# A change to a kernel

A Trainium2 kernel in raw Bass. Each change is traced through the code before it is run; then its result is given, and at the end why.

## The inputs

The reference program's inputs, by name, type and shape:

~~~text
x: float32 [64, 64, 128]
ctx_1024: float32 [64, 64, 128]
mask_BxS2_fk1: float32 [64, 64]
mask_BxS2_ik0: int32 [64, 64]
L0_xattn_Wq: float32 [128, 1024]
L0_xattn_Wk: float32 [128, 1024]
L0_xattn_Wv: float32 [128, 1024]
L0_xattn_Wo: float32 [1024, 128]
L0_ffn_rW1: float32 [128, 512]
L0_ffn_rb1: float32 [512]
L0_ffn_rW2: float32 [512, 512]
L0_ffn_rb2: float32 [512]
L0_ffn_rW3: float32 [512, 8]
L0_ffn_rb3: float32 [8]
L0_ffn_eW1: float32 [8, 128, 512]
L0_ffn_eb1: float32 [8, 512]
L0_ffn_eW2: float32 [8, 512, 128]
L0_ffn_eb2: float32 [8, 128]
L1_xattn_q_w: float32 [128, 128]
L1_xattn_q_b: float32 [128]
L1_xattn_k_w: float32 [128, 128]
L1_xattn_k_b: float32 [128]
L1_xattn_v_w: float32 [128, 128]
L1_xattn_v_b: float32 [128]
L1_ffn_kernel: bfloat16 [128, 128]
L1_ffn_input_scale: float32 [1]
L1_ffn_kernel_scale: float32 [1]
L1_ffn_bias: bfloat16 [128]
L2_xattn_Wq: float32 [128, 128]
L2_xattn_bq: float32 [128]
L2_xattn_Wk: float32 [128, 128]
L2_xattn_bk: float32 [128]
L2_xattn_Wv: float32 [128, 128]
L2_xattn_bv: float32 [128]
L2_xattn_Wo: float32 [128, 128]
L2_xattn_bo: float32 [128]
L2_ffn_router_w: float32 [8, 128]
L2_ffn_w1: float32 [8, 512, 128]
L2_ffn_b1: float32 [8, 512]
L2_ffn_w2: float32 [8, 128, 512]
L2_ffn_b2: float32 [8, 128]
L3_xattn_q_w: float32 [128, 128]
L3_xattn_q_b: float32 [128]
L3_xattn_k_w: float32 [128, 128]
L3_xattn_k_b: float32 [128]
L3_xattn_v_w: float32 [128, 128]
L3_xattn_v_b: float32 [128]
L3_xattn_o_w: float32 [128, 128]
L3_xattn_o_b: float32 [128]
L3_ffn_router_w: float32 [8, 128]
L3_ffn_experts_bias: float32 [8]
L3_ffn_w1: float32 [8, 128, 256]
L3_ffn_w3: float32 [8, 128, 256]
L3_ffn_w2: float32 [8, 256, 128]
L3_ffn_sw1: float32 [1, 128, 256]
L3_ffn_sw3: float32 [1, 128, 256]
L3_ffn_sw2: float32 [1, 256, 128]
~~~

## The kernel

This version passes the check below. Parts that the changes do not touch are left out, as marked.

~~~python
import itertools
from contextlib import ExitStack
import numpy as np
import concourse.bass as bass
from concourse import mybir
F32 = mybir.dt.float32
F32R = mybir.dt.float32r
BF16 = mybir.dt.bfloat16
U32 = mybir.dt.uint32
I32 = mybir.dt.int32
ALU = mybir.AluOpType
ACT = mybir.ActivationFunctionType
AX = mybir.AxisListType.X
P = 128
SEQ = 64
# ... lines 16 to 18 left out
HEADS = 16
PAIRS = HEADS // 2
# ... lines 21 to 67 left out
    def at(self, k, c):
        rest = k * self.off + c
        if self.i is None:
            return rest
        by = self.i * (self.stride * k)
        return by + rest if rest >= 0 else by - (-rest)
    def inside(self, n):
        return self.i is not None or 0 <= self.off < n
# ... lines 76 to 86 left out
    at = u.at(k, c)
# ... lines 88 to 93 left out
        self.banks = stack.enter_context(nc.psum_tensor("banks", [P, 8 * 512], F32))
        self.bank = [self.banks[:, 512 * n:512 * n + 512] for n in range(8)]
# ... lines 96 to 109 left out
    def sem(self, name):
        return self.stack.enter_context(self.nc.semaphore(name))
# ... lines 112 to 175 left out
def normalize(core, u, out, rstd, sem, k=1, c=0):
    at = u.at(k, c)
# ... lines 178 to 182 left out
def allocate(core, names, stack=None):
    for group in names:
        core.groups[group] = GROUPS[group]
        core.loaded[group] = core.sem("loaded_" + group)
        core.loads[group] = DMA_INC * len(GROUPS[group])
# ... lines 188 to 208 left out
    part = X_PIECES[n]
# ... lines 210 to 220 left out
def wide_attention(core, later):
    nc, args, w = core.nc, core.args, core.w
    hd = 64
    scale = hd ** -0.5
# ... lines 225 to 227 left out
    with ExitStack() as stack:
        sb = lambda name, shape, dt=F32: core.sb("wide_" + name, shape, dt, stack)
        sem = lambda name: core.stage_sem("wide_" + name)
# ... lines 231 to 242 left out
        probs_t, heads_t = (w[name][:].rearrange("p (f t) -> p f t", f=PAIRS) for name in ("wide_wq", "wide_wv"))
        probs = [sb("probs0", [P, PAIRS, 2, SEQ])[:], sb("probs1", [P, PAIRS, 2, SEQ])[:], w["wide_wk"][:].rearrange("p (f h k) -> p f h k", f=PAIRS, h=2)]
# ... lines 245 to 255 left out
        scored, topped, shifted, exped, masked = sem("scored"), sem("topped"), sem("shifted"), sem("exped"), sem("masked")
        summed, safe, inverted = sem("summed"), sem("safe"), sem("inverted")
        normed, pt_made, pt_taken, headed = sem("normed"), sem("pt_made"), sem("pt_taken"), sem("headed")
# ... lines 259 to 270 left out
        inside = lambda j: 0 <= j < TILES
# ... lines 272 to 274 left out
        with nc.Block() as block:
# ... lines 276 to 311 left out
            def _(pool):
                for s in range(TILES + LAG):
# ... lines 314 to 319 left out
                    if inside(b):
                        keys = key_mask[b // GROUP % MASKS][:].unsqueeze(2).to_broadcast([P, GROUP, 2, SEQ])
                        for h2 in range(2):
                            pool.wait_ge(exped, 2 * b + 1 + h2)
                            pool.sem_inc(settled, 1)
                            some = probs[b % KEPT][:, :, h2].rearrange("p (t f) k -> p t f k", f=2)
# ... lines 326 to 342 left out
            def _(dve):
# ... lines 344 to 392 left out
                for s in range(TILES + LAG):
# ... lines 394 to 402 left out
                    if inside(b):
                        dve.wait_ge(scored, b + 1)
                        for h2 in range(2):
                            nc.vector.tensor_reduce(top[:, h2], by_pair(s_bank[h2]), AX, ALU.max).then_inc(topped, 1)
                        if b >= KEPT:
                            dve.wait_ge(pt_made, 2 * (b - KEPT) + 2)
                        for h2 in range(2):
                            dve.wait_ge(topped, 2 * b + 1 + h2)
                            nc.vector.tensor_tensor(probs[b % KEPT][:, :, h2], by_pair(s_bank[h2]),
                                                    top[:, h2].unsqueeze(2).to_broadcast([P, PAIRS, SEQ]), ALU.subtract
                                                    ).then_inc(shifted, 1)
                    between(s, 2)
                    if inside(c):
                        dve.wait_ge(masked, 2 * c + 2)
                        by_head = probs[c % KEPT].rearrange("p f h k -> p (f h) k")
# ... lines 418 to 454 left out
            def _(act):
                arrived(core, act, "wide_q")
                nc.scalar.copy(wq_high[:], w["wide_wq"][:]).then_inc(split_high, 1)
                act.wait_ge(query_ready, 2)
                for s in range(TILES + LAG):
# ... lines 460 to 465 left out
                    if starts_group(s):
                        for t in range(GROUP):
                            ins = nc.scalar.activation(xhat[:, t], core.x[:, s + t], ACT.Identity,
                                                       bias=query_shift[:, s + t:s + t + 1], scale=query_scale[:, s + t:s + t + 1])
                        ins.then_inc(xhat_ready, 1)
                    if s == 0:
                        arrived(core, act, "wide_k")
                        nc.scalar.copy(wk_high[:], w["wide_wk"][:]).then_inc(split_high, 1)
                    if inside(d):
                        for n in range(2):
# ... lines 476 to 481 left out
                            nc.scalar.copy(heads_t[:, :, half(n)], by_pair(o_bank[n])).then_inc(ht_taken, 1)
                    if inside(e):
# ... lines 484 to 488 left out
                        nc.scalar.copy(probs_t[:, 0:4].rearrange("p f t -> p (f t)"), t_bank[:]).then_inc(pt_taken, 1)
                    if inside(c):
                        for n in range(2):
                            act.wait_ge(v_made, 2 * c + 1 + n)
                            nc.scalar.copy(v[c // 2 % 2][:, n, 2 * (c % 2):2 * (c % 2) + 2].rearrange("p t d -> p (t d)"), p_bank[n][:]
                                           ).then_inc(v_taken, 1)
                    if inside(e):
                        act.wait_ge(pt_made, 2 * e + 2)
                        nc.scalar.copy(probs_t[:, 4:8].rearrange("p f t -> p (f t)"), t_bank[:]).then_inc(pt_taken, 1)
                    if inside(p):
                        for n in range(2):
                            act.wait_ge(q_made, 2 * p + 1 + n)
                            nc.scalar.copy(q_t[p % 2][:, n], p_bank[n][:]).then_inc(q_taken, 1)
                    if inside(b):
                        for h2 in range(2):
                            act.wait_ge(shifted, 2 * b + 1 + h2)
                            nc.scalar.activation(probs[b % KEPT][:, :, h2], probs[b % KEPT][:, :, h2], ACT.Exp, scale=scale
                                                 ).then_inc(exped, 1)
                    if starts_group(s):
                        act.wait_ge(xt_made, g + 1)
                        nc.scalar.copy(x_high[:], t_bank[:]).then_inc(high_taken, 1)
# ... lines 510 to 513 left out
                        nc.scalar.copy(ctx_high[g % SLOTS][:, 0:TOK], ctx[g % SLOTS][:])
                        nc.scalar.copy(ctx_high[g % SLOTS][:, TOK:], ctx[g % SLOTS][:, 0:SEQ]).then_inc(ctx_high_ready, 1)
                    if s == TILES - 2:
                        arrived(core, act, "moe0")
                        nc.scalar.copy(core.rw1_high[:], w["moe0_rw1"][:]).then_inc(router_high, 1)
                    if s == TILES + LAG - 1:
                        act.wait_ge(next_turned, 1)
                        nc.scalar.copy(core.x_high[:], t_bank[:]).then_inc(next_high, 1)
                    if s == 1:
                        arrived(core, act, "wide_v")
                        nc.scalar.copy(wv_high[:], w["wide_wv"][:]).then_inc(split_high, 1)
            @block.tensor
            def _(pe):
# ... lines 527 to 534 left out
                def turn(e, n):
                    for k in range(4):
                        ins = nc.tensor.transpose(t_bank[:, k * P:(k + 1) * P],
                                                  probs[e % KEPT][:, 4 * n + k].rearrange("p h k -> p (h k)"), w["ident"][:])
# ... lines 539 to 557 left out
                for s in range(TILES + LAG):
                    p, b, c, e, d = stages(s)
                    if inside(b):
                        pe.wait_ge(q_taken, 2 * b + 2)
                        pe.wait_ge(k_taken, 2 * b + 2)
                        if b >= 1:
                            pe.wait_ge(shifted, 2 * b)
# ... lines 565 to 574 left out
                        ins.then_inc(scored, 1)
                    if inside(e):
# ... lines 577 to 579 left out
                        if e >= 1:
                            pe.wait_ge(pt_taken, 2 * e)
# ... lines 582 to 585 left out
                    if inside(e):
                        pe.wait_ge(pt_taken, 2 * e + 1)
# ... lines 588 to 620 left out
                    if starts_group(s):
                        g = s // GROUP
                        pe.wait_ge(xhat_ready, g + 1)
                        if inside(e):
                            pe.wait_ge(pt_taken, 2 * e + 2)
# ... lines 626 to 630 left out
                    if inside(e):
                        pe.wait_ge(pt_taken, 2 * e + 2)
# ... lines 633 to 636 left out
                        for t in range(GROUP):
                            for f in range(2):
                                for h2 in range(2):
                                    for n in range(2):
# ... lines 641 to 643 left out
                                        ins = nc.tensor.matmul(o_bank[n][half(h2), m * SEQ:(m + 1) * SEQ],
                                                               v[e // 2 % 2][rows, h2, block_of, at:at + hd],
                                                               probs_t[rows, m, half(n)], start=True, stop=True)
# ... lines 647 to 658 left out
    at = u.at(2, 0)
    span = slice(at, at + 2) if isinstance(at, int) else bass.ds(at, 2)
    return buffer[:, span, :]
def narrow_attention(core, name, over_keys, masked_keys, later=(), early=True):
    nc, w, args = core.nc, core.w, core.args
    hd = D // HEADS
    scale = hd ** -0.5
# ... lines 666 to 670 left out
    with ExitStack() as stack:
        sb = lambda n, shape, dt=F32: core.sb(f"{name}_{n}", shape, dt, stack)
        sem = lambda n: core.stage_sem(f"{name}_{n}")
# ... lines 674 to 681 left out
        probs = [sb(f"probs{n}", [P, 2, HEADS, SEQ]) for n in range(2)]
# ... lines 683 to 690 left out
        if over_keys:
            probs_t = [sb(f"probs_t{n}", [P, PAIRS, P]) for n in range(2)]
# ... lines 693 to 709 left out
        scored, topped, shifted, exped = sem("scored"), sem("topped"), sem("shifted"), sem("exped")
        v_made, v_taken = sem("v_made"), sem("v_taken")
        pt_made, pt_taken, headed = sem("pt_made"), sem("pt_taken"), sem("headed")
# ... lines 713 to 716 left out
        pt_bank = core.bank[4:6]
# ... lines 718 to 723 left out
        with nc.Block() as block:
# ... lines 725 to 742 left out
            def _(pool):
# ... lines 744 to 764 left out
                def spread_columns(u):
                    if masked_keys:
                        if u.past(2):
                            pool.wait_ge(scored, u.at(1, -1))
                        nc.gpsimd.tensor_copy(mask_stage[u.parity][:], duo_of(w["minus_huge"], u)).then_inc(mask_staged, 1)
                    pool.wait_ge(qk_taken, u.at(2, 2))
                    if u.past(1):
                        pool.wait_ge(scored, u.at(1, 0))
# ... lines 773 to 776 left out
                def add_halves(u):
                    for t in range(2):
                        pool.wait_ge(exped, u.at(2, 1 + t))
                        if u.past(1):
                            pool.wait_ge(summed, u.at(2, -1 + t))
                        part = probs[u.parity][:, t]
# ... lines 783 to 816 left out
            def _(dve):
# ... lines 818 to 853 left out
                def tops(u):
                    dve.wait_ge(scored, u.at(1, 1))
                    nc.vector.tensor_reduce(top[:].rearrange("p j n -> p (j n)"), core.banks[:, 0:4 * 512].rearrange("p (n k) -> p n k", k=SEQ),
                                            AX, ALU.max).then_inc(topped, 1)
# ... lines 858 to 872 left out
                def shift_down(b):
# ... lines 874 to 878 left out
                    dve.wait_ge(topped, b.at(1, 1))
                    for t in range(2):
                        scored_part = core.banks[:, 0:4 * 512].rearrange("p (j t g k) -> p t j g k", j=4, t=2, k=SEQ)[:, t]
                        ins = nc.vector.tensor_tensor(
                            probs[b.parity][:, t].rearrange("p (j g) k -> p j g k", j=4), scored_part,
                            top[:].rearrange("p j (t g) -> p t j g", t=2)[:, t].unsqueeze(3).to_broadcast([P, 4, 4, SEQ]),
                            ALU.subtract).then_inc(shifted, 1)
# ... lines 886 to 926 left out
                        shift_down(b)
                def duo_stats(f):
                    dve.wait_ge(added, f.at(1, 1))
                    for t in range(2):
                        ins = nc.vector.bn_stats(tile_of(core.stats, f, 2, t), tile_of(core.x, f, 2, t))
                    ins.then_inc(duo_stats_made, 1)
                pipelined(dve, DUOS, LAG, body, 4)
                some_links(for_next, NORM_LINKS)
                if over_keys:
                    some_links(prepare, PREPARE_LINKS)
            @block.scalar
            def _(act):
                arrived(core, act, name)
                act.wait_ge(norm_ready, 1)
                def body(s):
                    f, a, c, b, p = stages(s)
                    if s.off == DUOS // 2:
                        act.wait_ge(norm_ready, 2)
                    if f.inside(DUOS) and projects and over_keys:
                        act.wait_ge(ht_made, f.at(1, 1))
                        nc.scalar.copy(heads_t[:].rearrange(flat), h_bank[:, 0:256]).then_inc(ht_taken, 1)
                    if p.inside(DUOS):
                        act.wait_ge(xt_made, p.at(1, 1))
                        nc.scalar.copy(x_t[:], p_bank[:, 0:256]).then_inc(xt_taken, 1)
                    if a.inside(DUOS) and not over_keys:
                        act.wait_ge(headed, a.at(1, 1))
                        if a.past(1):
                            act.wait_ge(made_y, a.at(1, 0))
                        nc.scalar.copy(heads_t[:].rearrange("p t g q -> p (t g q)"), h_bank[:]).then_inc(ht_taken, 1)
                    def take_probs(t):
                        for n in range(2):
# ... lines 958 to 965 stand in the diff
                        act.wait_ge(projected, p.at(1, 1))
                        if p.past(2):
                            act.wait_ge(scored, p.at(1, -1))
                        nc.scalar.activation(col_t[p.parity][:], p_bank[:, 256:512], ACT.Identity, bias=w[col_b][:, 0:1]
                                             ).then_inc(qk_taken, 1)
                        nc.scalar.activation(row_t[p.parity][:].rearrange(flat), p_bank[:, 0:256], ACT.Identity,
                                             bias=w[row_b][:, 0:1]).then_inc(qk_taken, 1)
                    if s.inside(DUOS):
                        if s.past(2):
                            act.wait_ge(xt_made, s.at(1, -1))
                        for t in range(2):
                            at = s.at(2, t)
                            one = slice(at, at + 1) if isinstance(at, int) else bass.ds(at, 1)
                            ins = nc.scalar.activation(xhat[s.parity][:, t], tile_of(core.x, s, 2, t), ACT.Identity,
                                                       bias=shift[:, one], scale=core.rstd[:, one])
                        ins.then_inc(xhat_ready, 1)
                    if c.inside(DUOS) and over_keys:
                        take_probs(1)
                    if b.inside(DUOS):
                        if over_keys:
                            act.wait_ge(v_made, b.at(1, 1))
                            if b.past(2):
                                act.wait_ge(headed, b.at(2, -2))
                            else:
                                act.wait_ge(zeroed, 6)
                            for h2 in range(2):
                                rows = slice(SEQ * h2, SEQ * h2 + SEQ)
                                ins = nc.scalar.copy(
# ... lines 994 to 999 stand in the diff
                            nc.scalar.activation(part, part, ACT.Exp, scale=scale).then_inc(exped, 1)
                pipelined(act, DUOS, LAG, body, 4)
            @block.tensor
            def _(pe):
                arrived(core, pe, "ident", name)
                if name == "attn3":
                    nc.tensor.matmul(y_of(0), w["attn3_bv"][:], w["attn3_wo"][:], start=True, stop=True).then_inc(const_made, 1)
                arrived(core, pe, "route")
                keep_warm(core, s_bank[3], 10)
                if not over_keys:
                    pe.wait_ge(weighted, 1)
                pe.wait_ge(const_ready, 1)
                half = lambda b: slice(SEQ * b, SEQ * b + SEQ)
                def scores(u):
                    pe.wait_ge(spread, u.at(1, 1))
                    if u.past(1):
                        pe.wait_ge(shifted, u.at(2, 0))
                    if masked_keys:
                        pe.wait_ge(mask_staged, u.at(1, 1))
                    row_tiles = [slice(32 * j, 32 * j + 32) for j in range(4)]
                    for t in range(2):
                        out = lambda j, b: s_bank[j][half(b), t * 256:t * 256 + 256]
                        if masked_keys:
                            for b in range(2):
                                for j, r in enumerate(row_tiles):
                                    keys = mask_stage[u.parity][r, t].unsqueeze(1).to_broadcast([32, 4, SEQ])
                                    nc.tensor.matmul(out(j, b), w["batch_rows_bf"][r, half(b)], keys, start=True, stop=False)
                        for b in range(2):
                            for j, r in enumerate(row_tiles):
                                at = t * P + SEQ * b
                                ins = nc.tensor.matmul(out(j, b), row_t[u.parity][r, t, half(b)], col_bd[r, :, at:at + SEQ],
                                                       start=not masked_keys, stop=True)
                    ins.then_inc(scored, 1)
                def heads_back(u):
                    pe.wait_ge(normed, u.at(1, 1))
                    for t in range(2):
                        ins = nc.tensor.transpose(h_bank[:, t * P:(t + 1) * P], heads[:, t], w["ident"][:])
                    ins.then_inc(ht_made, 1)
                def x_back(u):
                    pe.wait_ge(xhat_ready, u.at(1, 1))
                    if u.past(2):
                        pe.wait_ge(v_taken, u.at(1, -1))
                    if u.past(1):
                        pe.wait_ge(qk_taken, u.at(2, 0))
                    for t in range(2):
# ... lines 1045 to 1051 stand in the diff
                        elif u.past(1):
                            pe.wait_ge(pt_taken, u.at(4, -1 + n))
                        for g in range(4):
                            f = 4 * n + g
                            ins = nc.tensor.transpose(pt_bank[n][:, g * P:g * P + P],
                                                      probs[u.parity][:, t, 2 * f:2 * f + 2].rearrange("p h k -> p (h k)"),
                                                      w["ident"][:])
                        ins.then_inc(pt_made, 1)
                def outputs(u):
                    pe.wait_ge(ht_taken, u.at(1, 1))
                    if over_keys:
                        for t in range(2):
                            ins = nc.tensor.matmul(y_of(t), heads_t[:, t], w[name + "_wo"][:], start=True, stop=True)
                    else:
                        if u.past(1):
                            pe.wait_ge(added, u.at(1, 0))
                        terms = [(g, x) for g in range(2) for x in range(2)]
                        for t in range(2):
                            for n, (g, x) in enumerate(terms):
                                for b in range(2):
                                    ins = nc.tensor.matmul(y_bank[half(b), 256 + t * P:256 + (t + 1) * P],
                                                           heads_t[:, t, g, half(x)], rows_w[:, g, x, b],
                                                           start=(n == 0), stop=(n == len(terms) - 1))
                    ins.then_inc(made_y, 1)
                def project(u):
                    pe.wait_ge(xt_taken, u.at(1, 1))
                    pe.wait_ge(ctx_landed[u.off % 4], u.minus(u.off % 4).at(4, DMA_INC))
                    context = ctx[u.off % 4][:].rearrange(flat)
                    rows, cols = (x_t[:], context) if over_keys else (context, x_t[:])
                    nc.tensor.matmul(p_bank[:, 256:512], w[col_w][:], cols, start=True, stop=True)
                    nc.tensor.matmul(p_bank[:, 0:256], w[row_w][:], rows, start=True, stop=True).then_inc(projected, 1)
# ... lines 1083 to 1100 left out
                def attend(u, t):
# ... lines 1102 to 1108 left out
                    for n in range(2):
                        pe.wait_ge(pt_taken, u.at(4, 2 * t + n + 1))
                        for g in range(4):
                            f = 4 * n + g
                            for b in range(2):
                                at = (t * PAIRS + f) * 2 * (hd + 1)
                                ins = nc.tensor.matmul(h_bank[half(b), at:at + 2 * (hd + 1)], probs_t[t][:, f, half(b)],
# ... lines 1116 to 1118 left out
                def attend_over_queries(u):
# ... lines 1120 to 1122 left out
                    for t in range(2):
                        for g in range(2):
                            for j in range(4):
                                f = 4 * g + j
                                ins = nc.tensor.matmul(
                                    h_bank[32 * j:32 * j + 32, (2 * t + g) * P:(2 * t + g + 1) * P],
                                    v_bd[u.parity][:, t, f].rearrange("p b h d -> p (b h d)"),
                                    probs[u.parity][:, t, 2 * f:2 * f + 2].rearrange("p h l -> p (h l)"), start=True, stop=True)
# ... lines 1131 to 1164 left out
    at = u.at(UNIT, 0)
# ... lines 1166 to 1211 left out
def fp8_product(core):
    nc, w = core.nc, core.w
    with ExitStack() as stack:
        sb = lambda n, shape, dt=F32: core.sb("fp8_" + n, shape, dt, stack)
        pair = lambda n, shape, dt=F32: [sb(f"{n}{k}", shape, dt) for k in range(2)]
        sem = lambda n: core.stage_sem("fp8_" + n)
# ... lines 1218 to 1224 left out
        shifted = sem("shifted")
# ... lines 1226 to 1232 left out
        with nc.Block() as block:
            @block.vector
            def _(dve):
                def shifts(tiles):
                    nc.vector.scalar_tensor_tensor(shift[:, tiles], core.mean[:, tiles], -1.0, core.rstd[:, tiles],
                                                   ALU.mult, ALU.mult).then_inc(shifted, 1)
# ... lines 1239 to 1303 left out
            def _(act):
                act.wait_ge(shifted, 1)
                def normalise_unit(u):
                    if u == UNITS // 2:
                        act.wait_ge(shifted, 2)
                    if u >= 2:
                        act.wait_ge(valued, u - 1)
                    for t in range(UNIT):
                        at = u * UNIT + t
                        ins = nc.scalar.activation(x_bf[u % 2][:, t], core.x[:, at], ACT.Identity, bias=shift[:, at:at + 1],
                                                   scale=core.rstd[:, at:at + 1])
# ... lines 1315 to 1318 left out
                    nc.scalar.activation(value[u % 2][:], x_bf[u % 2][:].rearrange("p t c -> p (t c)"), ACT.Copy,
                                         scale=inverses[:, 0:1]).then_inc(valued, 1)
                def guard_unit(u):
# ... lines 1322 to 1324 left out
                    nc.scalar.activation(guard[u % 2][:], rounded[u % 2][:], ACT.Copy, scale=2.0 ** 64 / 470 * 2.0 ** 64
                                         ).then_inc(guarded, 1)
                def take_turned(u):
# ... lines 1328 to 1330 left out
                    nc.scalar.copy(x_qt[u % 2][:], t_bf[u % 2]).then_inc(xt_taken, 1)
                def cast_unit(u):
# ... lines 1333 to 1335 left out
                    nc.scalar.activation(y_bf[u % 2][:], y_bank[u % 2][:], ACT.Copy, scale=product[:, 0:1]).then_inc(y_cast, 1)
# ... lines 1337 to 1380 left out
def sparse_experts(core, name, out=None):
# ... lines 1382 to 1393 left out
    with ExitStack() as stack:
        sb = lambda n, shape, dt=F32: core.sb(f"{name}_{n}", shape, dt, stack)
        sem = lambda n: core.stage_sem(f"{name}_{n}")
# ... lines 1397 to 1407 left out
        before = sb("before", [P, 2, (TILES + 1) * EXPERTS], BF16)
# ... lines 1409 to 1467 left out
        with nc.Block() as block:
# ... lines 1469 to 1662 left out
            def _(act):
                arrived(core, act, name, "route")
                def take_logits(u):
# ... lines 1666 to 1668 left out
                    nc.scalar.copy(logits_t[u % 2][:], lt_bank[u % 2][:, 0:P]).then_inc(lt_taken, 1)
                for u in range(UNITS):
# ... lines 1671 to 1673 left out
                    nc.scalar.copy(x_t[:, u if gated else u % 2], core.bank[u % 2][:]).then_inc(xt_taken, 1)
# ... lines 1675 to 1678 left out
                nc.scalar.activation(lean[:], apart[:], ACT.Tanh, scale=0.5).then_inc(leaned, 1)
                for q in range(UNITS):
                    act.wait_ge(hot_made, 2 * q + 1)
                    g, k = slice(8 * q, 8 * q + 8), 8 * q // TILES
                    nc.scalar.activation(block_hot[:, g, 0], in_block[:, g], ACT.Copy, scale=w["route_p"][:, k:k + 1])
                    for n in range(8 * q, 8 * q + ACT_TILES):
                        ins = nc.scalar.activation(block_hot[:, n, 1], in_block[:, n], ACT.Copy, scale=n % TILES + 1.0)
                    ins.then_inc(hot_act, 1)
                def stage(b):
# ... lines 1688 to 1690 left out
                    nc.scalar.copy(staged[b % STAGED][:], w[name + "_pack"][:, bass.ds(e, 1), :].rearrange("p a c -> p (a c)")
# ... lines 1692 to 1696 left out
                for n in range(len(order) + TO_HIDDEN):
                    if items(n):
# ... lines 1699 to 1702 left out
                        nc.scalar.copy(xb_t[b % DEEP][:], turn_bank[b % 2][:, 0:P]).then_inc(turn_taken, 1)
# ... lines 1704 to 1713 left out
                for u in range(UNITS):
                    act.wait_ge(y_landed[u], 2 * DMA_INC)
                    for k in range(1 if gated else 0, 2):
                        for t in range(UNIT):
                            at = u * UNIT + t
                            ins = nc.scalar.activation(y_in[:, k, at], y_in[:, k, at], ACT.Copy, scale=weight[:, k, at:at + 1])
# ... lines 1720 to 1844 left out
def attention_into_experts(core, d, out):
# ... lines 1846 to 1848 left out
    scale = hd ** -0.5
    flat = "p t c -> p (t c)"
    STEPS_ALL = DUOS + 4
    nf = 2
    hid_cols = nf * P
    cols = w["moe3_pack"].shape[2]
    w2_at = 2 * hid_cols
    first_e = 1
    results = nc.dram_tensor("moe3_results", (2 * TOKENS + SLOT_SPACE, D), F32).ap()
    by_token = lambda ap: ap.rearrange("(p t) c -> p t c", p=P)
    with ExitStack() as stack:
        sb = lambda n, shape, dt=F32: core.sb(f"{name}_{n}", shape, dt, stack)
        sem = lambda n: core.stage_sem(f"{name}_{n}")
        until_back = core.sb("moe3_until_back", [P, 2 * TILES * P], F32, stack)
        y_in = until_back[:].rearrange("p (k t c) -> p k t c", k=2, c=P)
        ctx = [sb(f"ctx{n}", [P, 2, P]) for n in range(4)]
        shift = sb("shift", [P, TILES])
        xhat = [sb(f"xhat{n}", [P, 2, P]) for n in range(2)]
        x_t = sb("x_t", [P, 2 * P])
        row_t = [sb(f"row_t{n}", [P, 2, P]) for n in range(2)]
        col_bd = [until_back[:, 6144 + 1024 * n:7168 + 1024 * n].rearrange("p (g c) -> p g c", g=4) for n in range(2)]
        group_bias = sb("group_bias", [P, 4])
        top = sb("top", [P, 4, 8])
        probs = [until_back[:, 2048 * n:2048 * n + 2048].rearrange("p (t h k) -> p t h k", t=2, k=SEQ) for n in range(2)]
        inverse = sb("inverse", [P, 2 * HEADS])
        based = [sb(f"based{n}", [P, 2, P]) for n in range(2)]
        constant = sb("constant", [P, P])
        probs_t = [until_back[:, 4096 + 1024 * n:5120 + 1024 * n].rearrange("p (f q) -> p f q", q=P) for n in range(2)]
        v_bd = [sb(f"v_bd{n}", [P, 2, 2, PAIRS, 2, hd + 1]) for n in range(2)]
        heads = sb("heads", [P, 2, P])
        heads_t = sb("heads_t", [P, 2, P])
        ctx_landed = [sem(f"ctx_landed{n}") for n in range(4)]
# ... lines 1881 to 1887 stand in the diff
        ht_made, ht_taken, made_y = sem("ht_made"), sem("ht_taken"), sem("made_y")
        based_ready, added, duo_stats_made = sem("based_ready"), sem("added"), sem("duo_stats_made")
        scale_link, pick_link, filled = sem("scale_link"), sem("pick_link"), sem("filled")
        quad_normed, row_ready, rt_made, rt_taken = sem("quad_normed"), sem("row_ready"), sem("rt_made"), sem("rt_taken")
        logits_made, logits_taken = sem("logits_made"), sem("logits_taken")
        chosen_made, ranked, rank_taken, seen_made = sem("chosen_made"), sem("ranked"), sem("rank_taken"), sem("seen_made")
        s_bank, pt_bank, p_bank, h_bank = core.bank[0:4], core.bank[4:6], core.bank[6], core.bank[7]
        y_of = lambda t: h_bank[:, 256 + t * P:256 + (t + 1) * P]
        row_of = lambda v: v.rearrange("p (t e) -> p t e", e=EXPERTS)
        LOGITS_AT, RANKS_AT = 288, 320
        small_bank = lambda late: pt_bank[0] if late else h_bank
        rank_of = lambda late: row_of(small_bank(late)[:, RANKS_AT:RANKS_AT + QUAD * EXPERTS])
        inside = lambda u: 0 <= u < DUOS
        pair = lambda buffer, u: buffer[:, 2 * u:2 * u + 2]
        moe = lambda n, shape, dt=F32: core.sb(f"moe3_{n}", shape, dt, stack)
        signal = lambda n: core.stage_sem(f"moe3_{n}")
        counts_u = moe("counts_u", [P, EXPERTS], U32)
        blocks_of, left = moe("blocks_of", [P, EXPERTS]), moe("left", [P, EXPERTS])
        sums = moe("sums", [P, EXPERTS, EXPERTS])
        ends, passed, skipped = moe("ends", [P, EXPERTS]), moe("passed", [P, EXPERTS]), moe("skipped", [P, EXPERTS])
        place_of = moe("place_of", [P, 2])
        known_at = moe("known_at", [1, 2, P], I32)
        lean, weight = moe("lean", [P, TILES]), moe("weight", [P, 2, TILES])
        staged = [moe(f"staged{n}", [P, cols]) for n in range(STAGED)]
        x_rows = [moe(f"x_rows{n}", [P, ROW]) for n in range(LOADS)]
        xb_t = [moe(f"xb_t{n}", [P, P]) for n in range(DEEP)]
        hidden = [moe(f"hidden{n}", [P, nf, P]) for n in range(DEEP)]
        gate = [moe(f"gate{n}", [P, nf, P]) for n in range(DEEP)]
        y_rows = [moe(f"y_rows{n}", [P, P]) for n in range(GATHERS)]
        route, counted, spelled = signal("route"), signal("counted"), signal("spelled")
        known, leaned, weighted = signal("known"), signal("leaned"), signal("weighted")
# ... lines 1919 to 1932 left out
        with nc.Block() as block:
# ... lines 1934 to 2000 left out
            def _(dve):
# ... lines 2002 to 2121 left out
                def tops(u, banks):
                    for j in banks:
                        if j == 0:
                            dve.wait_ge(scored, u + 1)
                        nc.vector.tensor_reduce(top[:, j], s_bank[j][:].rearrange("p (n k) -> p n k", k=SEQ), AX, ALU.max
                                                ).then_inc(topped, 1)
                def shift_down(u, j):
                    if j == 0 and u >= 2:
                        dve.wait_ge(pt_made, 4 * u - 4)
                    dve.wait_ge(topped, 4 * u + 1 + j)
                    ins = nc.vector.tensor_tensor(
                        probs[u % 2][:, :, 4 * j:4 * j + 4], s_bank[j][:].rearrange("p (t g k) -> p t g k", t=2, k=SEQ),
                        top[:, j].rearrange("p (t g) -> p t g", t=2).unsqueeze(3).to_broadcast([P, 2, 4, SEQ]), ALU.subtract)
                    if j == 3:
                        ins.then_inc(shifted, 1)
# ... lines 2137 to 2242 left out
                take_logits(12, 4, 24, pt_bank[0])
# ... lines 2244 to 2252 left out
                take_logits(13, 4, 28, pt_bank[1])
# ... lines 2254 to 2313 left out
            def _(act):
                arrived(core, act, name)
                act.wait_ge(norm_ready, 1)
                def row(u):
                    act.wait_ge(quad_normed, u // 2 + 1)
                    for t in range(2 * u, 2 * u + 2):
                        ins = nc.scalar.activation(d.xhat[:, t, 0:P], core.x[:, t], ACT.Identity, bias=d.shift[:, t:t + 1],
                                                   scale=core.rstd[:, t:t + 1])
                    ins.then_inc(row_ready, 1)
                def take_rows(n, first, count):
                    act.wait_ge(rt_made, n + 1)
                    at = first % 2 * 2 * P
                    nc.scalar.copy(d.x_t[:, first // 2, at:at + 2 * P * count], pt_bank[1][:, 0:2 * P * count]).then_inc(rt_taken, 1)
                def stage(b):
                    e = act.value_load(known_at[0:1, 0, b:b + 1], min_val=first_e, max_val=first_e + EXPERTS - 1)
                    if b >= STAGED:
                        act.wait_ge(y_taken, place_at[b - STAGED] + 1)
                    nc.scalar.copy(staged[b % STAGED][:], w["moe3_pack"][:, bass.ds(e, 1), :].rearrange("p a c -> p (a c)")
                                   ).then_inc(staged_w, 1)
                def open_gate(m):
                    act.wait_ge(hid_made, m + 1)
                    if m >= DEEP:
                        act.wait_ge(hid_ready, m - DEEP + 1)
                    nc.scalar.activation(gate[m % DEEP][:].rearrange("p f t -> p (f t)"), hid_bank[m % DEEP][:, 0:hid_cols], ACT.Silu
                                         ).then_inc(gate_ready, 1)
                for s in range(STEPS_ALL):
                    f, c, b, p = s - 4, s - 3, s - 2, s - 1
                    if s == DUOS // 2:
                        act.wait_ge(norm_ready, 2)
                    if inside(f):
                        act.wait_ge(ht_made, f + 1)
                        nc.scalar.copy(heads_t[:].rearrange(flat), h_bank[:, 0:256]).then_inc(ht_taken, 1)
                    if inside(p):
                        act.wait_ge(xt_made, p + 1)
                        nc.scalar.copy(x_t[:], p_bank[:, 0:256]).then_inc(xt_taken, 1)
                    def take_probs(t):
                        for n in range(2):
# ... lines 2351 to 2358 stand in the diff
                        act.wait_ge(projected, p + 1)
                        if p >= 2:
                            act.wait_ge(scored, p - 1)
                        else:
                            act.wait_ge(biased, 1)
                        for g in range(4):
                            ins = nc.scalar.activation(col_bd[p % 2][:, g], p_bank[:, 256:512], ACT.Identity, bias=group_bias[:, g:g + 1],
                                                       scale=w["group_mask"][:, g:g + 1])
                        ins.then_inc(qk_taken, 1)
                        nc.scalar.activation(row_t[p % 2][:].rearrange(flat), p_bank[:, 0:256], ACT.Identity, bias=w["attn3_bq"][:, 0:1]
                                             ).then_inc(qk_taken, 1)
                    if inside(s):
                        if s >= 2:
                            act.wait_ge(xt_made, s - 1)
                        for t in range(2):
                            at = 2 * s + t
                            ins = nc.scalar.activation(xhat[s % 2][:, t], core.x[:, at], ACT.Identity, bias=shift[:, at:at + 1],
                                                       scale=core.rstd[:, at:at + 1])
                        ins.then_inc(xhat_ready, 1)
                    if inside(c):
                        take_probs(1)
                    if inside(b):
                        act.wait_ge(v_made, b + 1)
                        if b >= 2:
                            act.wait_ge(headed, 2 * b - 2)
                        else:
                            act.wait_ge(zeroed, 6)
                        for h2 in range(2):
                            rows = slice(SEQ * h2, SEQ * h2 + SEQ)
                            ins = nc.scalar.copy(v_bd[b % 2][rows, :, :, :, h2, 0:hd].rearrange("p t b f d -> p (t b f) d"),
                                                 p_bank[rows, 0:256].rearrange("p (n d) -> p n d", d=hd))
                        ins.then_inc(v_taken, 1)
                    if 0 <= s - 6 < 12:
                        row(s - 6)
                        take_rows(s - 6, s - 6, 1)
                    if s == 18:
# ... lines 2395 to 2405 stand in the diff
                open_gate(4)
                open_gate(5)
                row(14)
                row(15)
                take_rows(13, 14, 2)
                for m in range(6, 13):
                    open_gate(m)
                act.wait_ge(chosen_made, QUADS)
                for n in range(TAKEN_EARLY, len(order) + TO_HIDDEN):
                    if item(n) and item(n)[0]:
                        b = item(n)[1]
                        act.wait_ge(turned, b + 1)
                        if b >= DEEP:
                            act.wait_ge(hid_made, place_at[b - DEEP] + 1)
                        nc.scalar.copy(xb_t[b % DEEP][:], turn_bank[b % 2][:, 0:P]).then_inc(turn_taken, 1)
                    if item(n - TO_HIDDEN):
                        open_gate(n - TO_HIDDEN)
                    if n == SHARED_FIRST - 4:
                        act.wait_ge(known, 1)
                        for b in range(2):
                            stage(b)
                    if item(n + 1) and item(n + 1)[0] and item(n + 1)[1] >= 2:
                        stage(item(n + 1)[1])
                nc.scalar.activation(lean[:], d.apart[:], ACT.Tanh, scale=0.5).then_inc(leaned, 1)
                act.wait_ge(weighted, 1)
                for u in range(UNITS):
                    act.wait_ge(y_landed[u], 2 * DMA_INC)
                    for t in range(UNIT):
                        at = u * UNIT + t
                        ins = nc.scalar.activation(y_in[:, 1, at], y_in[:, 1, at], ACT.Copy, scale=weight[:, 1, at:at + 1])
                    ins.then_inc(rows_scaled, 1)
            @block.tensor
            def _(pe):
                arrived(core, pe, "ident", name, "moe3", "route")
                nc.tensor.matmul(y_of(0), w["attn3_bv"][:], w["attn3_wo"][:], start=True, stop=True).then_inc(const_made, 1)
                keep_warm(core, s_bank[3], 10)
                pe.wait_ge(const_ready, 1)
                half = lambda b: slice(SEQ * b, SEQ * b + SEQ)
                def scores(u):
                    pe.wait_ge(qk_taken, 2 * u + 2)
                    if u >= 1:
                        pe.wait_ge(shifted, u)
                    for t in range(2):
                        for b in range(2):
                            for j in range(4):
                                r, at = slice(32 * j, 32 * j + 32), t * P + SEQ * b
                                ins = nc.tensor.matmul(s_bank[j][half(b), t * 256:t * 256 + 256], row_t[u % 2][r, t, half(b)],
                                                       col_bd[u % 2][r, :, at:at + SEQ], start=True, stop=True)
                    ins.then_inc(scored, 1)
                def heads_back(u):
                    pe.wait_ge(normed, u + 1)
                    for t in range(2):
                        ins = nc.tensor.transpose(h_bank[:, t * P:(t + 1) * P], heads[:, t], w["ident"][:])
                    ins.then_inc(ht_made, 1)
                def x_back(u):
                    pe.wait_ge(xhat_ready, u + 1)
                    if u >= 2:
                        pe.wait_ge(v_taken, u - 1)
                    if u >= 1:
                        pe.wait_ge(qk_taken, 2 * u)
                    for t in range(2):
# ... lines 2467 to 2473 stand in the diff
                        elif u >= 1:
                            pe.wait_ge(pt_taken, 4 * u - 1 + n)
                        for g in range(4):
                            f = 4 * n + g
                            ins = nc.tensor.transpose(pt_bank[n][:, g * P:g * P + P],
                                                      probs[u % 2][:, t, 2 * f:2 * f + 2].rearrange("p h k -> p (h k)"), w["ident"][:])
                        ins.then_inc(pt_made, 1)
                def outputs(u):
                    pe.wait_ge(ht_taken, u + 1)
                    for t in range(2):
                        ins = nc.tensor.matmul(y_of(t), heads_t[:, t], w["attn3_wo"][:], start=True, stop=True)
                    ins.then_inc(made_y, 1)
                def project(u):
                    pe.wait_ge(xt_taken, u + 1)
                    pe.wait_ge(ctx_landed[u % 4], (u // 4 + 1) * DMA_INC)
                    nc.tensor.matmul(p_bank[:, 256:512], w["attn3_wk"][:], ctx[u % 4][:].rearrange(flat), start=True, stop=True)
                    nc.tensor.matmul(p_bank[:, 0:256], w["attn3_wq"][:], x_t[:], start=True, stop=True).then_inc(projected, 1)
                def values(u):
                    pe.wait_ge(qk_taken, min(2 * u + 4, 2 * DUOS))
                    if u == DUOS - 1:
                        pe.wait_ge(v_taken, u)
                    for t in range(2):
                        for b in range(2):
                            for h2 in range(2):
                                at = (2 * t + b) * SEQ
                                ins = nc.tensor.matmul(p_bank[half(h2), at:at + SEQ], ctx[u % 4][:, t, half(b)],
                                                       w["attn3_wv"][:, half(h2)], start=True, stop=True)
                    ins.then_inc(v_made, 1)
                def attend(u, t):
                    if t == 0:
                        pe.wait_ge(v_taken, u + 1)
                        if u >= 1:
                            pe.wait_ge(added, u)
                    for n in range(2):
                        pe.wait_ge(pt_taken, 4 * u + 2 * t + n + 1)
                        for g in range(4):
                            f = 4 * n + g
                            for b in range(2):
                                at = (t * PAIRS + f) * 2 * (hd + 1)
                                ins = nc.tensor.matmul(h_bank[half(b), at:at + 2 * (hd + 1)], probs_t[t][:, f, half(b)],
                                                       v_bd[u % 2][:, t, b, f].rearrange("p h d -> p (h d)"), start=True, stop=True)
                    ins.then_inc(headed, 1)
                def rows_back(u, at):
                    pe.wait_ge(row_ready, u + 1)
                    for t in range(2):
                        ins = nc.tensor.transpose(pt_bank[1][:, at + t * P:at + t * P + P], d.xhat[:, 2 * u + t, 0:P], w["ident"][:])
                    return ins
                def make_logits(n, first, count, bank):
                    pe.wait_ge(rt_taken, n + 1)
# ... lines 2523 to 2566 left out
                for s in range(STEPS_ALL):
# ... lines 2568 to 2600 left out
                    if s == STEPS_ALL - 2:
                        pe.wait_ge(shifted, DUOS)
                        for m in range(4):
                            to_hidden(m)
                make_logits(12, 12, 2, pt_bank[0])
# ... lines 2606 to 2618 left out
                make_logits(13, 14, 2, pt_bank[1])
# ... lines 2620 to 2653 left out
        self.ring, self.at = ring, {}
# ... lines 2655 to 2694 left out
def capacity_experts(core):
# ... lines 2696 to 2700 left out
    with ExitStack() as stack:
        sb = lambda n, shape, dt=F32: core.sb(f"moe0_{n}", shape, dt, stack)
        sem = lambda n: core.stage_sem(f"moe0_{n}")
# ... lines 2704 to 2737 left out
        with nc.Block() as block:
# ... lines 2739 to 2872 left out
            def _(act):
# ... lines 2874 to 2888 left out
                def rows(name, u, out):
                    for g in range(2):
                        bank = bank_of(name, u, g)
                        nc.scalar.copy(out[g][0:half, :], bank[0:half, :]).then_inc(taken[uses.bank(name, u, g)], 1)
# ... lines 2893 to 2897 left out
                for s in range(STEPS):
                    c = s - 5
                    if 1 <= s < UNITS:
                        act.wait_ge(transposed, s)
                        nc.scalar.copy(x_high[:], t_bank[:]).then_inc(high_taken, 1)
# ... lines 2903 to 2915 left out
                    if s - 1 in range(UNITS):
                        act.wait_ge(route, CHAIN * (s - 1) + 2)
                        nc.scalar.activation(score[:], score[:], ACT.Exp).then_inc(squashed, 1)
# ... lines 2919 to 2923 left out
                    if s - 1 in range(UNITS):
                        u = s - 1
                        for d in range(2):
                            bank = bank_of("dispatch", u, d)
                            at = u % GROUP * ucols + 2 * d * SLOTS
                            nc.scalar.copy(
# ... lines 2930 to 3038 left out
                        nc.tensor.matmul(small[:, 0:UNIT * EXPERTS], w["earlier"][:], chosen[:].rearrange("p t e -> p (t e)"),
                                         start=True, stop=True).then_inc(placed, 1)
# ... lines 3041 to 3082 left out
        core = Core(nc, stack, args)
        small = ["const", "attn1", "moe_const", "route", "dispatch", "fp8", "attn2", "attn3"]
        allocate(core, ["ident"] + small)
        core.rows, core.cleared = nc.dram_tensor("moe3_rows", (SLOT_SPACE, ROW), F32).ap(), core.sem("moe3_cleared")
# ... lines 3087 to 3156 left out
    earlier = (token[:, None] // SEQ == token[None, :] // SEQ) & (token[:, None] < token[None, :])
# ... lines 3158 to 3213 left out
~~~

## The check

Each version is built for the chip and then run in the instruction-level simulator with its race detector on. The run must end, and the outputs must be finite and agree with the reference within bounds. A version can fail by a data race, a semaphore race, a deadlock, NaN or inf, wrong values, a read of memory that it has not written, or a refusal by the build. The simulator fills memory that was never written with NaN and refuses most reads of bytes that still belong to an earlier tile.

## Change 1, to the kernel above

~~~diff
--- before.py
+++ after.py
@@ -958,8 +958,8 @@
                             act.wait_ge(pt_made, c.at(4, 2 * t + n + 1))
                             if n == 0 and c.past(1):
                                 act.wait_ge(headed, c.at(2, -1 + t))
-                            nc.scalar.copy(probs_t[t][:, 4 * n:4 * n + 4].rearrange("p f q -> p (f q)"), pt_bank[n][:]
-                                           ).then_inc(pt_taken, 1)
+                            nc.scalar.activation(probs_t[t][:, 4 * n:4 * n + 4].rearrange("p f q -> p (f q)"), pt_bank[n][:],
+                                                 ACT.Exp, scale=scale).then_inc(pt_taken, 1)
                     if c.inside(DUOS) and over_keys:
                         take_probs(0)
                     if p.inside(DUOS):
@@ -994,6 +994,7 @@
                                     v_bd[b.parity][rows, :, :, :, h2, 0:hd].rearrange("p t b f d -> p (t b f) d"),
                                     p_bank[rows, 0:256].rearrange("p (n d) -> p n d", d=hd))
                             ins.then_inc(v_taken, 1)
+                            return
                         for t in range(2):
                             act.wait_ge(shifted, b.at(2, 1 + t))
                             part = probs[b.parity][:, t].rearrange("p h k -> p (h k)")
@@ -1045,7 +1046,7 @@
                         ins = nc.tensor.transpose(p_bank[:, t * P:(t + 1) * P], xhat[u.parity][:, t], w["ident"][:])
                     ins.then_inc(xt_made, 1)
                 def probs_back(u, t):
-                    pe.wait_ge(exped, u.at(2, 1 + t))
+                    pe.wait_ge(shifted, u.at(2, 1 + t))
                     for n in range(2):
                         if t == 1:
                             pe.wait_ge(pt_taken, u.at(4, 1 + n))
@@ -1881,7 +1882,7 @@
         zeroed, const_made, const_ready, norm_ready = (sem(n) for n in ("zeroed", "const_made", "const_ready", "norm_ready"))
         xhat_ready, xt_made, xt_taken = sem("xhat_ready"), sem("xt_made"), sem("xt_taken")
         projected, qk_taken, biased = sem("projected"), sem("qk_taken"), sem("biased")
-        scored, topped, shifted, exped = sem("scored"), sem("topped"), sem("shifted"), sem("exped")
+        scored, topped, shifted = sem("scored"), sem("topped"), sem("shifted")
         v_made, v_taken = sem("v_made"), sem("v_taken")
         pt_made, pt_taken, headed = sem("pt_made"), sem("pt_taken"), sem("headed")
         inverted, normed = sem("inverted"), sem("normed")
@@ -2351,8 +2352,8 @@
                             act.wait_ge(pt_made, 4 * c + 2 * t + n + 1)
                             if n == 0 and c >= 1:
                                 act.wait_ge(headed, 2 * c - 1 + t)
-                            nc.scalar.copy(probs_t[t][:, 4 * n:4 * n + 4].rearrange("p f q -> p (f q)"), pt_bank[n][:]
-                                           ).then_inc(pt_taken, 1)
+                            nc.scalar.activation(probs_t[t][:, 4 * n:4 * n + 4].rearrange("p f q -> p (f q)"), pt_bank[n][:],
+                                                 ACT.Exp, scale=scale).then_inc(pt_taken, 1)
                     if inside(c):
                         take_probs(0)
                     if inside(p):
@@ -2395,11 +2396,6 @@
                         row(12)
                         row(13)
                         take_rows(12, 12, 2)
-                    if inside(b):
-                        act.wait_ge(shifted, b + 1)
-                        for t in range(2):
-                            part = probs[b % 2][:, t].rearrange("p h k -> p (h k)")
-                            nc.scalar.activation(part, part, ACT.Exp, scale=scale).then_inc(exped, 1)
                     if s == STEPS_ALL - 2:
                         for m in range(4):
                             open_gate(m)
@@ -2467,7 +2463,7 @@
                         ins = nc.tensor.transpose(p_bank[:, t * P:(t + 1) * P], xhat[u % 2][:, t], w["ident"][:])
                     ins.then_inc(xt_made, 1)
                 def probs_back(u, t):
-                    pe.wait_ge(exped, 2 * u + 1 + t)
+                    pe.wait_ge(shifted, u + 1)
                     for n in range(2):
                         if t == 1:
                             pe.wait_ge(pt_taken, 4 * u + 1 + n)
~~~

### Trace

1. The hunks in diff order.
 - `take_probs` in `narrow_attention`: the ACT copy `pt_bank[n]` → `probs_t[t]` becomes an `Exp` with immediate `scale`; it still increments `pt_taken`.
 - The `b` stage of the narrow ACT body: a `return` after the `v_bd` copy, so no in-place Exp over `probs` and no `exped` when `over_keys`.
 - Narrow `probs_back`: the wait moves from `exped` to `shifted`, same count `u.at(2, 1 + t)`.
 - `attention_into_experts`: the semaphore `exped` is no longer made.
 - Its `take_probs`: copy becomes Exp, as above.
 - Its ACT loop: the in-place Exp block, with `act.wait_ge(shifted, b + 1)`, is removed.
 - Its `probs_back`: waits for `shifted` at `u + 1`.

2. Narrow `take_probs`. Is Exp after the transpose the same function? DVE writes score minus top, PE transposes `probs[...][:, t, 2*f:2*f+2]` (128 columns, four per bank, 512 fp32 = 2 KiB), and ACT writes [128, 512] into `probs_t[t][:, 4n:4n+4]`. Exp is per element and `scale` is one constant, so it commutes with the transpose. Input and output are fp32; ScalarE may read PSUM and write SBUF. Softmax sums are not read from `probs`: `v_bd` has `hd + 1` columns and `attend` multiplies `probs_t` by it, so exponentials are in the operand that is summed. `scale` is a local of the function.

3. Masked keys: does PE now transpose something that is not finite? Masked scores are the finite sum of `minus_huge` and a score, unless the constant were infinite; an infinite one would already have met 0 in the matmul with `batch_rows_bf`. Each shifted value is finite, and Exp of a masked one, scaled, is 0. No NaN is introduced.

4. The `return`. In `body(s)` the remaining statements after the inserted line are only the `for t in range(2)` Exp loop; nothing else follows before `pipelined(act, DUOS, LAG, body, 4)`. For `over_keys` False the return is not reached, and `exped` goes on as before. The only other printed waiter on the narrow `exped` is `add_halves` on Pool, paired with `summed`. Would it hang when `over_keys`? Its call site is left out; sums over keys come from the extra column of `v_bd`, so the printed code gives no use for it in that mode.

5. Narrow `probs_back`. `shift_down` puts `.then_inc(shifted, 1)` on each of the two `tensor_tensor` instructions. Trip u=0: counts 1 and 2, waits 1 and 2. Trip u=5: increments reach 11 and 12, waits 11 and 12. Last: 2·DUOS−1 and 2·DUOS. Each wait names the write of its own `t` half, and only DVE increments it. It closes by the count.

6. WAR on `probs`: previously ACT also wrote it. Now only DVE writes and PE reads. In the merged kernel, `dve.wait_ge(pt_made, 4 * u - 4)` for u=2 is 4: all four groups of u=0 (two t, two n). For u=15 it is 56, the end of u=13, same parity. Correct. The narrow guard stands in left-out lines 874 to 878; removing ACT as a writer adds no new writer.

7. Merged `probs_back`. DVE increments `shifted` once per duo, on j == 3. Wait `u + 1`: u=0 → 1, u=7 → 8, u=15 → 16. The j = 0..2 writes precede j = 3 on DVE, whose queue the Trainium skill (PSUM) states is strict FIFO, and the removed ACT wait `b + 1` rested on that same last increment. Both t halves are written by each j, so t=0 is complete too.

8. `pt_bank` reuse. `probs_back(u, 0)` waits for `pt_taken` 4u−1+n, and t=1 waits for 4u+1+n. For u=3: 11 and 12, then 13 and 14. ACT's increment now sits on the Exp that reads the bank, so the PE write follows the read. `headed` still guards `probs_t` with `2 * c - 1 + t`. `attend` waits for `pt_taken` 4u+2t+n+1, the exponentials themselves.

9. What went with the old `exped`? ACT did Exp after `row(s - 6)` and `take_rows(s - 6, s - 6, 1)` in its step, so a PE wait on `exped` also implied that `take_rows` had read `pt_bank[1][:, 0:256]`. Does another wait cover the next `probs_back(u, 0)`, n=1, which writes that bank? Example s=6: ACT takes row duo 0 from `pt_bank[1]` after `take_probs(1)` of c=3 (`pt_taken` = 16). `probs_back(4, 0)`, n=1 waits for `pt_taken` 16, which precedes that row copy, and `shifted` 5 comes from DVE. Neither names `rt_taken`. `make_logits(n, ...)` does: `pe.wait_ge(rt_taken, n + 1)`. If it is issued before the next `probs_back(u, 0)`, the bank is covered. `outputs` also covers it, since `ht_taken` of the next step is issued by ACT after the copy. The PE call order, lines 2568 to 2600, is left out, so this stays open but is not shown to fail.

10. `p_bank`: did `exped` cover the `v_bd` copy? `x_back` waits for `v_taken` u−1 and `qk_taken` 2u itself; `attend` waits for `v_taken` u+1; the last `values` waits for `v_taken` 15. These stand alone.

11. Tail of the merged loop: at s=18, b=16 is outside, so the removed block did nothing there; `to_hidden` waits for `shifted` DUOS, unchanged. PE waits on DVE, DVE on PE's earlier `pt_made` and `scored`; no new cycle appears. No printed line in `attention_into_experts` still uses `exped`.

12. Weighing. Arithmetic, counts and operands agree. The riskiest new access is PE's transpose into `pt_bank[1]` after `take_rows`: the printed `rt_taken` wait in `make_logits` closes it if issued in time, and a data race would be the first failure otherwise. For the main access, the transpose of freshly shifted `probs`, `pe.wait_ge(shifted, u + 1)` closes it. The forecast is a pass, with that left-out order as the main doubt.

Verdict before the run: it passes the check (chance of passing: 73 in 100).

### Result

The version failed with a data race.

~~~text
PsumBankConflict: PSUM bank conflict (core 0): PE WRITE(banks) and the earlier Activation READ(banks) both use PSUM bank 5, partitions 0-31, and nothing orders them: the earlier instruction is Activation instruction #1578 and engine PE is only synchronized with Activation instructions through #1577.
Prior Instruction I-22794 : ACT TensorCopy wait:S[attn3_rt_made]>=1 out=[dt.float32@moe3_x_t_set:[[4096, 128], [1, 256]]] in=[dt.float32@banks_set+2560:[[4096, 128], [1, 256]]]  update:S[attn3_rt_taken]++1
Current Instruction I-25433 :  PE Matmult wait:S[attn3_pt_taken]>=16 out=[dt.float32@banks_set+2560:[[4096, 128], [1, 128]]] in=[dt.float32@ident_sb_set:[[128, 128], [1, 128]], dt.float32@moe3_until_back_set+512:[[8192, 128], [1, 128]]] start_tensor_calc=True stop_tensor_calc=True is_transpose=True tile_size=(128, 128) tile_position=(0, 0) 
~~~

## Trying a fix

Step 9 found this. ACT #1578 is `take_rows(0, 0, 1)`, reading bank 5 after `rt_made` 1; `pt_taken` 16 is `probs_back(4, 0)` with n=1, ordered only through #1577. Since the read increments `rt_taken`, PE needs `rt_taken` u - 3 from u=4 on.

~~~diff
--- before.py
+++ after.py
@@ -2465,4 +2465,6 @@
                 def probs_back(u, t):
                     pe.wait_ge(shifted, u + 1)
+                    if t == 0 and u >= 4:
+                        pe.wait_ge(rt_taken, u - 3)
                     for n in range(2):
                         if t == 1:
~~~

For u=4 to 15 the wait asks for `rt_taken` 1 to 12, the early row copies. The old `exped` wait stood behind the same copies in ACT's order, so no new cycle arises, and `quad_normed` is implied again. The narrow kernel has no such row copy. What remains is a hidden second ordering in left-out lines, which seems unlikely. Chance of passing: 90 in 100.

The patched version passed the check.

The run confirms the cure: `rt_taken` counts the row copy itself, so the change stays whole. It was not run on a chip. The wait also holds the n = 0 transposes, which write `pt_bank[0]`, a bank `take_rows` does not read; placed just before the n = 1 group it would keep that overlap.

## Why change 1 failed

The rule is in the message: one PSUM bank, two engines, "nothing orders them". Before the change ACT's Exp, later in the same step, signalled `exped`; `shifted` comes from DVE and does not imply this ACT read: behind it, `scores(4)` waits for `qk_taken` 10, which ACT gives at s = 5, before the row copy.

A chip is exposed as well: the PSUM page of the Trainium skill says such an overlap in one quadrant raises `PSUM_COLLISION` and spoils the read. Columns 0 to 255, which the copy reads, can also be overwritten before ACT copies them.

The trace in hindsight. The forecast was wrong. Step 9 found the exact place, then left the `make_logits` wait open as possible cover and stated flatly that `outputs` also covers the bank, which the message shows to be false. Step 12 counted the `make_logits` wait as closing it "if issued in time".

Neither cover was tied to this write. `outputs(3)` waits for `ht_taken` 4, and ACT gives that only at s = 7. `make_logits` waits for `rt_taken` on its own account. Nothing printed puts either ahead of `probs_back(4, 0)` on PE. On the printed lines the removed `exped` wait was the only one shown to stand between the pair, so a data race was the forecast those lines supported.

Step 8 is too narrow: it closes reuse of `pt_bank` by `pt_taken` alone, though `take_rows` also reads `pt_bank[1]` and signals `rt_taken`. The other counts recounted (4, 56, 16, and 11 to 14) agree with the code.

To carry over. When a wait on one engine's semaphore is replaced by a wait on another's, list every earlier access of the first engine that the old count implied and that conflicts with an access the old wait put after it, including reads of the same PSUM bank by unrelated stages, and find for each an ordering that still holds.
